# A change to a kernel

A Trainium2 kernel in raw Bass. Each change is traced through the code before it is run; then its result is given, and at the end why.

## The inputs

From the reference program:

~~~python
kernel_name = 'mk_vit_tower_d1_tok_img1024_r4_a7ff59'
~~~

The reference program's inputs, by name, type and shape:

~~~text
x: float32 [64, 3, 64, 64]
L0_tok_W1: float32 [768, 256]
L0_tok_b1: float32 [256]
L0_tok_W2: float32 [256, 256]
L0_tok_b2: float32 [256]
L0_attn_B_w: float32 [64, 256]
L0_attn_C_w: float32 [256, 64]
L0_attn_gate_w: float32 [256, 256]
L0_attn_gate_b: float32 [256]
L0_attn_log_decay: float32 [256]
L0_ffn_rW1: float32 [256, 512]
L0_ffn_rb1: float32 [512]
L0_ffn_rW2: float32 [512, 4]
L0_ffn_rb2: float32 [4]
L0_ffn_We1: float32 [4, 256, 1024]
L0_ffn_be1: float32 [4, 1024]
L0_ffn_We2: float32 [4, 1024, 256]
L0_ffn_be2: float32 [4, 256]
~~~

## The kernel

This version passes the check below. Parts that the changes do not touch are left out, as marked.

~~~python
import concourse.bass as bass
from concourse import mybir
TOKENS, D, KP, S, R, E, HID = 1024, 256, 768, 64, 512, 4, 1024
SEQ = 16
P = 128
G = TOKENS // P
GH = G // 2
HT = TOKENS // 2
DC, KC, RC, HC = D // P, KP // P, R // P, HID // P
TOPK = 2
NA = -(-(TOPK * HT - E * (P - 1)) // P)
NAP = NA + NA % 2
NT = NA + (TOPK * TOKENS - NA * P + E * (P - 1)) // P
TILE_BITS = P.bit_length() - 1
NTP = NT + 1
EPS = 1e-5
C_IDENT, C_IOTA, C_TRI, C_ONES = 0, 128, 256, 384
C_IOTA20 = 512
C_THR8 = C_IOTA20 + NTP
C_TOK1 = C_THR8 + G
C_PAD = C_TOK1 + G
C_ORDER = C_PAD + 1
C_RESET = C_ORDER + E * 2 * E
C_NEGHALF = C_RESET + E * G // 2
C_COLS = C_NEGHALF + G
V_B1, V_GB, V_LD, V_RB1, V_RW2 = 0, DC, 2 * DC, 3 * DC, 3 * DC + RC
V_COLS = V_RW2 + RC * E
def tower(nc, xT, w1, w2, b2, bw, cw, gw, rw1, rb2, we1, be1, we2, be2, vecs, consts, out):
    f32, f32r, i32 = mybir.dt.float32, mybir.dt.float32r, mybir.dt.int32
    ALU = mybir.AluOpType
    ACT = mybir.ActivationFunctionType
    AX = mybir.AxisListType
    BASE = 16512
    KB = 1024
    def place(name, shape, at, dt=f32):
        return nc.alloc_sbuf_tensor_at(name, [P] + shape, dt, offset=BASE + int(at * KB))
# ... lines 37 to 98 left out
    CH = 168.75
# ... lines 100 to 109 left out
    def row(at, *specs):
        for name, shape, dt in specs:
            size = 4
            for n in shape:
                size *= n
            yield place(name, shape, at, dt)
            at += -(-size // 32) / 32
# ... lines 117 to 124 left out
    RT = 152.75
# ... lines 126 to 145 left out
    xn_rows = nc.dram_tensor("xn_rows", [TOKENS, D], f32, kind="Internal").ap()
    bank = [nc.alloc_psum_tensor(f"bank{i}", [P, 512], f32) for i in range(8)]
    def sem(name):
        return nc.alloc_semaphore(name)
# ... lines 150 to 180 left out
    def half(k):
        return slice(k * HT, (k + 1) * HT)
    def rows(g):
        return slice(g * P, (g + 1) * P)
    def bf(ap):
        return ap.bitcast(f32)
    RB = (4, 5, 1)
    FULL = range(4, 18)
    with nc.Block() as block:
# ... lines 190 to 225 left out
            def inverse_deviation(n):
                k = n % 2
                pool.wait_ge(veps_ok, n + 1)
                nc.gpsimd.tensor_tensor(rstd[:, 4 * k:4 * k + 4], veps[:, 4 * k:4 * k + 4],
                                        cst[:, C_NEGHALF:C_NEGHALF + 4], ALU.pow).then_inc(rstd_ok, 1)
            def w1e_low(e, c):
                pool.wait_ge(w1e_hi_ok, DC * e + c + 1)
                nc.gpsimd.tensor_tensor(w1e_lo[:, e, c], w1e_raw[:, e, c], bf(w1e_hi[:, e, c]),
                                        ALU.subtract).then_inc(w1e_ok, 1)
            def w2e_low(e, part):
                s = slice(4 * part, 4 * part + 4)
                pool.wait_ge(w2e_hi_ok, 2 * e + part + 1)
                nc.gpsimd.tensor_tensor(w2e_lo[:, e, s], w2e_raw[:, e, s], bf(w2e_hi[:, e, s]),
                                        ALU.subtract).then_inc(w2e_ok, 1)
# ... lines 240 to 260 left out
            def gather(j):
                if j >= NT:
                    return
                if j >= 2:
                    pool.wait_ge(gathered[j % 2], 16 * (j // 2))
                    pool.wait_ge(xgT_done, j - 1)
                nc.gpsimd.indirect_dma_start(
                    out=xg[:, j % 2, :], out_offset=None, in_=xn_rows[:, :],
                    in_offset=bass.IndirectOffsetOnAxis(ap=gather_idx[:, j:j + 1], axis=0),
                ).then_inc(gathered[j % 2], 16)
# ... lines 271 to 299 left out
        def _(act):
            def hi_part(dst, src, done):
                nc.scalar.activation(dst, src, ACT.Copy).then_inc(done, 1)
            act.dma_start(vec[:, :], vecs[:, :]).then_inc(vec_in, 16)
            def table(i, fn):
                nc.scalar.activation(unused[:, i:i + 1], vec[:, 0:1], fn)
            def x_high(hf, k):
                n = hf * KC + k
                act.wait_ge(x_in[n], 32 if hf == 0 else 16)
                if hf == 0:
                    nc.scalar.activation(w1_hi[:, k, :], w1_raw[:, k, :], ACT.Copy)
                hi_part(x_hi[:, k, half(hf)], x_raw[:, k, half(hf)], x_hi_ok)
            def silu(k, oc):
                act.wait_ge(embed_done, k * DC + oc + 1)
                b = bank[k * DC + oc]
                nc.scalar.activation(h1_raw[:, oc, half(k)], b[:, :], ACT.Silu, bias=vec[:, V_B1 + oc:V_B1 + oc + 1])
                nc.scalar.activation(h1_hi[:, oc, half(k)], b[:, :], ACT.Silu,
                                     bias=vec[:, V_B1 + oc:V_B1 + oc + 1]).then_inc(silu_done, 1)
            def w1e_high(e, c):
                act.wait_ge(w1e_in[e], 16)
                hi_part(w1e_hi[:, e, c], w1e_raw[:, e, c], w1e_hi_ok)
            def w2e_high(e, part):
                s = slice(4 * part, 4 * part + 4)
                act.wait_ge(w2e_in[e], 16)
                hi_part(w2e_hi[:, e, s], w2e_raw[:, e, s], w2e_hi_ok)
            def normalise(n):
                act.wait_ge(shift_ok, n + 1)
                for g in range(4 * (n % 2) + 2, 4 * (n % 2) + 4):
                    nc.scalar.activation(xn[:, g, :], h[:, g, :], ACT.Identity, bias=shift[:, g:g + 1],
                                         scale=rstd[:, g:g + 1]).then_inc(xn_a_ok, 1)
            def xT_high(n):
                for c in range(DC):
                    act.wait_ge(xnT_done, n * DC + c + 1)
                    hi_part(xT_hi[:, c, half(n % 2)], bank[(n % 2) * DC + c][:, :], xT_hi_ok)
            def bu_high(k):
                act.wait_ge(bu_done, k + 1)
                hi_part(bu_hi[:, half(k)], bank[2 * k][:, :], bu_hi_ok)
            def gates(k, oc):
                act.wait_ge(gate_done, k * DC + oc + 1)
                nc.scalar.activation(gate[:, oc, half(k)], bank[4 + 2 * k + oc][:, :], ACT.Sigmoid,
                                     bias=vec[:, V_GB + oc:V_GB + oc + 1]).then_inc(gate_ok, 1)
            def router(n):
                rc = n % RC
                act.wait_ge(router_done, n + 1)
                if n == 2:
                    act.wait_ge(xn_stored[0], 16)
                if n >= 3:
                    act.wait_ge(rh_used, n - 2)
                for dst in (rh_raw[n % 3], rh_hi[n % 3]):
                    ins = nc.scalar.activation(dst[:, :], bank[RB[n % 3]][:, :], ACT.Gelu,
                                               bias=vec[:, V_RB1 + rc:V_RB1 + rc + 1])
                ins.then_inc(rh_hi_ok, 1)
# ... lines 352 to 364 left out
            x_high(1, 4)
            x_high(1, 5)
            act.wait_ge(mid_in, 96)
            hi_part(bw_st[:, :, 0:S], bw_raw[:, :, :], wsm_hi_ok)
            hi_part(gw_hi[:, :, :], gw_raw[:, :, :], wsm_hi_ok)
            hi_part(cw_hi[:, :], cw_raw[:, :], wsm_hi_ok)
            hi_part(rw2_st[:, :, 0:E], vec[:, V_RW2:V_RW2 + RC * E].rearrange("p (c e) -> p c e", e=E), wsm_hi_ok)
            hi_part(rw1_hi[:, :, :], rw1_raw[:, :, :], wsm_hi_ok)
            silu(1, 0)
            silu(1, 1)
            normalise(0)
            xT_high(0)
            table(1, ACT.Sigmoid)
            w1e_high(0, 0)
            bu_high(0)
            w1e_high(0, 1)
            gates(0, 0)
            gates(0, 1)
            w1e_high(1, 0)
            normalise(1)
            xT_high(1)
            w1e_high(1, 1)
            bu_high(1)
            w1e_high(2, 0)
            gates(1, 0)
            w1e_high(2, 1)
            gates(1, 1)
            table(2, ACT.Gelu)
            w1e_high(3, 0)
            normalise(2)
            w1e_high(3, 1)
            xT_high(2)
            w2e_high(0, 0)
            w2e_high(0, 1)
            w2e_high(1, 0)
            router(0)
            router(1)
            normalise(3)
            router(2)
            xT_high(3)
            router(3)
            act.wait_ge(rh_used, RC)
            nc.scalar.activation(logitsT[0][0:2 * E, :], bank[0][0:2 * E, :], ACT.Copy).then_inc(logitsT_ok, 1)
            router(4)
            router(5)
            router(6)
            router(7)
            w2e_high(1, 1)
            act.wait_ge(attn_ok, 2 * DC)
            w2e_high(2, 0)
            w2e_high(2, 1)
            act.wait_ge(rh_used, 2 * RC)
            nc.scalar.activation(logitsT[1][0:2 * E, :], bank[2][0:2 * E, :], ACT.Copy).then_inc(logitsT_ok, 1)
            table(3, ACT.Exp)
            act.wait_ge(shifted_ok, 2)
            nc.scalar.activation(ex[:, :, :], lg[:, :, :], ACT.Exp).then_inc(exp_ok, 1)
            act.wait_ge(h2_stored, 48)
            def xg_high(j, par):
                act.wait_ge(xgT_done, j + 1)
                hi_part(xg_hi[:, par], bank[3][:, 0:D].rearrange("p (c t) -> p c t", c=DC), xg_hi_ok)
            def gelu(j, par, first):
                for n in range(2):
                    act.wait_ge(hT_done, 2 * j + n + 1)
                    if not first and n == 0:
                        act.wait_ge(down_done, j - 1)
                    src = bank[6 + n][:, :].rearrange("p (c t) -> p c t", t=P)
                    nc.scalar.activation(hT_raw[:, par, 4 * n:4 * n + 4], src, ACT.Gelu)
                    nc.scalar.activation(hT_hi[:, par, 4 * n:4 * n + 4], src, ACT.Gelu).then_inc(gelu_ok, 1)
            def weigh(j, par, first):
                act.wait_ge(y_ok, j + 1)
                if not first:
                    act.wait_ge(scattered, 16 * (j - 1))
                nc.scalar.activation(y_w[:, par, :], y[:, par, :], ACT.Copy,
                                     scale=slot_w[:, bass.ds(j, 1)]).then_inc(yw_ok, 1)
            def step(i, par, lo=True):
                if lo or i + 1 < NT:
                    xg_high(i + 1, 1 - par)
                gelu(i - 1, 1 - par, False)
                weigh(i - 2, par, False)
            xg_high(0, 0)
            table(4, ACT.Gelu)
            w2e_high(3, 0)
            xg_high(1, 1)
            w2e_high(3, 1)
            xg_high(2, 0)
            gelu(0, 0, True)
            xg_high(3, 1)
            gelu(1, 1, True)
            act.wait_ge(idx_ok, 2)
            weigh(0, 0, True)
            xg_high(4, 0)
            gelu(2, 0, False)
            weigh(1, 1, True)
            with act.Fori(FULL.start, FULL.stop, 2) as i:
                step(i, 0)
                step(i + 1, 1)
            for i in range(FULL.stop, NT + 2):
                if i - 1 < NT:
                    gelu(i - 1, (i - 1) % 2, False)
                weigh(i - 2, i % 2, False)
        @block.vector
        def _(dve):
            steps = [0]
            V = nc.vector
            def then(ins):
                steps[0] += 1
                ins.then_inc(dve_step, 1)
                dve.wait_ge(dve_step, steps[0])
            def lo_part(dst, src, hi, done):
                V.tensor_tensor(dst, src, bf(hi), ALU.subtract).then_inc(done, 1)
            V.memset(zero[:, :], 0.0).then_inc(zero_ok, 1)
            then(V.memset(carry[:, :], 1.0))
            V.memset(carry[:, :].rearrange("p (b t) -> p b t", t=SEQ)[:, :, 0:1], 0.0)
            then(V.memset(powers[:, :, :], 1.0))
            def x_low(hf, k):
                dve.wait_ge(x_hi_ok, hf * KC + k + 1)
                if hf == 0:
                    V.tensor_tensor(w1_lo[:, k, :], w1_raw[:, k, :], bf(w1_hi[:, k, :]), ALU.subtract)
                lo_part(x_lo[:, k, half(hf)], x_raw[:, k, half(hf)], x_hi[:, k, half(hf)], x_ok)
            def h1_low(k):
                for oc in range(DC):
                    dve.wait_ge(silu_done, k * DC + oc + 1)
                    lo_part(h1_lo[:, oc, half(k)], h1_raw[:, oc, half(k)], h1_hi[:, oc, half(k)], h1_ok)
            def normalise(n, meanwhile=None):
                k = n % 2
                gs = range(4 * k, 4 * k + 4)
                for g in gs:
                    last = V.bn_stats(stats[:, g, :], h[:, g, :])
                then(last)
                for g in gs:
                    last = V.bn_aggr(mv[:, g, :], stats[:, g, :])
                then(last)
                V.tensor_scalar(veps[:, 4 * k:4 * k + 4], mv[:, 4 * k:4 * k + 4, 1], EPS, None,
                                ALU.add).then_inc(veps_ok, 1)
                if meanwhile:
                    meanwhile()
                dve.wait_ge(rstd_ok, n + 1)
                V.scalar_tensor_tensor(shift[:, 4 * k:4 * k + 4], mv[:, 4 * k:4 * k + 4, 0], -1.0,
                                       rstd[:, 4 * k:4 * k + 4], ALU.mult, ALU.mult).then_inc(shift_ok, 1)
                for g in gs[0:2]:
                    V.tensor_scalar(xn[:, g, :], h[:, g, :], mv[:, g, 0:1], rstd[:, g:g + 1], ALU.subtract,
                                    ALU.mult).then_inc(xn_v_ok, 1)
            def xT_low(n):
                k = n % 2
                for c in range(DC):
                    dve.wait_ge(xT_hi_ok, n * DC + c + 1)
                    lo_part(xT_lo[:, c, half(k)], bank[k * DC + c][:, :], xT_hi[:, c, half(k)], xT_ok)
            def embedded(k):
                for g in range(4 * k, 4 * k + 4):
                    dve.wait_ge(tok_done, g + 1)
                    V.tensor_tensor(h[:, g, :], bank[4 + g % 4][:, 0:D], b2_bc[:, :], ALU.add).then_inc(h_ok, 1)
                dve.wait_ge(h_ok, 4 * (k + 1))
            def bu_low(k):
                dve.wait_ge(bu_hi_ok, k + 1)
                lo_part(bu_lo[:, half(k)], bank[2 * k][:, :], bu_hi[:, half(k)], bu_ok)
            def attend_sum(k, oc):
                n = k * DC + oc
                dve.wait_ge(c_done, n + 1)
                sv = scan_out[:, oc, half(k)].rearrange("p (b t) -> p b t", t=SEQ)
                then(V.tensor_tensor(sv, bank[2 * k + 1 - oc][:, :].rearrange("p (b t) -> p b t", t=SEQ),
                                     powers[:, oc, :].unsqueeze(1).broadcast_to([P, HT // SEQ, SEQ]), ALU.mult))
                then(V.tensor_tensor_scan(scan_out[:, oc, half(k)], carry[:, :], scan_out[:, oc, half(k)], 0.0,
                                          ALU.mult, ALU.add))
            def attend_gate(k, oc):
                n = k * DC + oc
                gv = gate[:, oc, half(k)].rearrange("p (b t) -> p b t", t=SEQ)
                sv = scan_out[:, oc, half(k)].rearrange("p (b t) -> p b t", t=SEQ)
                dve.wait_ge(gate_ok, n + 1)
                V.tensor_tensor(gv[:, :, 1:SEQ], gv[:, :, 1:SEQ], sv[:, :, 0:SEQ - 1], ALU.mult)
                V.memset(gv[:, :, 0:1], 0.0).then_inc(attn_ok, 1)
            def attend(k, oc):
                attend_sum(k, oc)
                attend_gate(k, oc)
            def residual(k):
                for b in range(2 * k, 2 * k + 2):
                    dve.wait_ge(attnT_done, b + 1)
                    pair = h[:, 2 * b:2 * b + 2, :].rearrange("p g n -> p (g n)")
                    V.tensor_tensor(pair, bank[4 + b][:, :], pair, ALU.add).then_inc(h2_ok, 1)
                dve.wait_ge(h2_ok, 2 * (k + 1))
            def rh_low(n):
                dve.wait_ge(rh_hi_ok, n + 1)
                lo_part(rh_lo[n % 3][:, :], rh_raw[n % 3][:, :], rh_hi[n % 3][:, :], rh_ok)
# ... lines 547 to 586 left out
            def mark(ins):
                steps[0] += 1
                ins.then_inc(dve_step, 1)
                return steps[0]
            def up(ap, n):
                return ap.unsqueeze(2).broadcast_to([P, ap.shape[1], n])
            def lead(ap, n):
                return ap.unsqueeze(1).broadcast_to([P, n, ap.shape[1]])
            def ge(ap):
                return ap.rearrange("p e g -> p g e")
            def flat(ap):
                return ap.rearrange("p e g -> p (e g)")
            def choose(k):
                s = slice(4 * k, 4 * k + 4)
                n = 4
                dve.wait_ge(logits_done, k + 1)
                parts = bank[(6, 2)[k]][:, 0:G * 2 * E].rearrange("p (g e) -> p g e", e=2 * E)[:, s]
                then(V.tensor_tensor(lg[:, s, :], parts[:, :, 0:E], lead(rb2_bc[:, :], n), ALU.add))
                then(V.tensor_tensor(lg[:, s, :], parts[:, :, E:2 * E], lg[:, s, :], ALU.add))
                pj = lg[:, s, :].unsqueeze(2).broadcast_to([P, n, E, E])
                pe_ = lg[:, s, :].unsqueeze(3).broadcast_to([P, n, E, E])
                V.tensor_tensor(beats[:, s, :, 0, :], pj, pe_, ALU.is_gt)
                compared = mark(V.tensor_tensor(beats[:, s, :, 1, :], pj, pe_, ALU.is_ge))
                topped = mark(V.tensor_reduce(lmax[:, s], lg[:, s, :], AX.X, ALU.max))
                dve.wait_ge(dve_step, compared)
                b4 = beats[:, s, :, :, :].rearrange("p g e k j -> p g (e k j)")
                masked = mark(V.tensor_tensor(b4, b4, lead(cst[:, C_ORDER:C_ORDER + 2 * E * E], n), ALU.mult))
                dve.wait_ge(dve_step, topped)
                V.tensor_tensor(lg[:, s, :], lg[:, s, :], up(lmax[:, s], E), ALU.subtract).then_inc(shifted_ok, 1)
                dve.wait_ge(dve_step, masked)
                then(V.tensor_reduce(rank[:, s, :], beats[:, s, :, :, :].rearrange("p g e k j -> p g e (k j)"), AX.X,
                                     ALU.add))
                then(V.tensor_scalar(ge(mask[:, k]), rank[:, s, :], TOPK - 0.5, None, ALU.is_lt))
            def count_up(k, done):
                V.tensor_tensor_scan(flat(incl[:, k]), cst[:, C_RESET:C_RESET + E * GH], flat(mask[:, k]), 0.0, ALU.mult,
                                     ALU.add).then_inc(done, 1)
            def first_positions():
                dve.wait_ge(counts_a_done, 1)
                low, total = bank[7][:, 0:E], bank[7][:, E:2 * E]
                counted = mark(V.tensor_tensor(full_a[:, :, :], up(total, GH), lead(cst[:, C_THR8 + 1:C_THR8 + 1 + GH], E),
                                               ALU.is_ge))
                ranked = mark(V.tensor_tensor(rank_a[:, :, :], incl[:, 0], up(low, GH), ALU.add))
                V.tensor_copy(count_a[:, :], total)
                V.memset(first[:, 0:1], 0.0)
                dve.wait_ge(dve_step, counted)
                then(V.tensor_reduce(nfull[:, :], full_a[:, :, :], AX.X, ALU.add))
                summed = mark(V.tensor_tensor_scan(first[:, 1:E], cst[:, C_ONES:C_ONES + E - 1], nfull[:, 0:E - 1], 0.0,
                                                   ALU.mult, ALU.add))
                dve.wait_ge(dve_step, ranked)
                inside = mark(V.scalar_tensor_tensor(in_a[:, :, :], up(nfull[:, :], GH), float(P), rank_a[:, :, :],
                                                     ALU.mult, ALU.is_ge))
                dve.wait_ge(dve_step, summed)
                placed = mark(V.scalar_tensor_tensor(pos_a[:, :, :], up(first[:, :], GH), float(P), rank_a[:, :, :],
                                                     ALU.mult, ALU.add))
                dve.wait_ge(dve_step, inside)
                then(V.tensor_tensor(in_a[:, :, :], in_a[:, :, :], mask[:, 0], ALU.mult))
                dve.wait_ge(dve_step, placed)
                then(V.tensor_tensor(sel_a[:, :, :], in_a[:, :, :], pos_a[:, :, :], ALU.mult))
            def first_slots():
                V.tensor_reduce(top_a[:, 1, :], ge(sel_a[:, :, :]), AX.X, ALU.max)
                then(V.tensor_reduce(top_a[:, 0, :], ge(sel_a[:, :, :]), AX.X, ALU.add))
                then(V.tensor_tensor(top_a[:, 0, :], top_a[:, 0, :], top_a[:, 1, :], ALU.subtract))
                then(V.tensor_scalar(slot_a[:, :], top_a[:, :, :].rearrange("p a g -> p (a g)"), -1.0, None, ALU.add))
                V.tensor_scalar(hi_a[:, :], slot_a[:, :], TILE_BITS, None, ALU.logical_shift_right)
                then(V.tensor_scalar(lo_a[:, :], slot_a[:, :], P - 1, None, ALU.bitwise_and))
                then(V.tensor_tensor(ohhi_a[:, :, :], up(hi_a[:, :], NAP), lead(cst[:, C_IOTA20:C_IOTA20 + NAP], 2 * GH),
                                     ALU.is_equal))
                V.tensor_tensor(tabrhs_a[:, :, :].rearrange("p (a g) j -> p a g j", a=2),
                                ohhi_a[:, :, :].rearrange("p (a g) j -> p a g j", a=2),
                                cst[:, C_TOK1:C_TOK1 + GH].unsqueeze(1).unsqueeze(3).broadcast_to([P, 2, GH, NAP]),
                                ALU.mult)
                rh_low(6)
                dve.wait_ge(h2_stored, 32)
                for a in range(2):
                    s = slice(a * GH, (a + 1) * GH)
                    V.tensor_tensor(ohlo_a[:, s, :], lead(cst[:, C_IOTA:C_IOTA + P], GH), up(lo_a[:, s], P),
                                    ALU.is_equal).then_inc(onehot_a_ok, 1)
            def first_tiles():
                rh_low(7)
                then(V.tensor_tensor(reach_a[:, :, :], up(cst[:, C_IOTA20:C_IOTA20 + NA], E - 1),
                                     lead(first[:, 1:E], NA), ALU.is_ge))
                then(V.tensor_reduce(ef_a[:, :], reach_a[:, :, :], AX.X, ALU.add))
                V.tensor_copy(e_of_tile[:, 0:NA], ef_a[:, :]).then_inc(emap_a_ok, 1)
                dve.wait_ge(table_a_done, 1)
                for idx in (gather_idx, scatter_idx):
                    V.tensor_scalar(idx[:, 0:NA], bank[0][:, 0:NA], -1.0, None, ALU.add).then_inc(idx_a_ok, 1)
            def second_positions():
                dve.wait_ge(exp_ok, 1)
                then(V.tensor_reduce(lsum[:, :], ex[:, :, :], AX.X, ALU.add))
                then(V.reciprocal(lrec[:, :], lsum[:, :]))
                V.tensor_tensor(pr[:, :, :], ex[:, :, :], up(lrec[:, :], E), ALU.mult)
                V.memset(start[:, 0:1], 0.0)
                then(V.tensor_scalar(taken[:, :], first[:, :], -1.0, float(NA), ALU.mult, ALU.add))
                then(V.scalar_tensor_tensor(taken[:, :], taken[:, :], 0.0, nfull[:, :], ALU.max, ALU.min))
                dve.wait_ge(counts_done, 1)
                low, total = bank[2][:, 0:E], bank[2][:, E:2 * E]
                then(V.tensor_tensor(full[:, :, :], up(total, G), lead(cst[:, C_THR8:C_THR8 + G], E), ALU.is_gt))
                then(V.tensor_reduce(ntile[:, :], full[:, :, :], AX.X, ALU.add))
                then(V.tensor_tensor(left[:, :], ntile[:, :], taken[:, :], ALU.subtract))
                then(V.tensor_tensor_scan(start[:, 1:E], cst[:, C_ONES:C_ONES + E - 1], left[:, 0:E - 1], 0.0, ALU.mult,
                                          ALU.add))
                then(V.tensor_tensor(shiftb[:, :], start[:, :], taken[:, :], ALU.subtract))
                then(V.tensor_scalar(shiftb[:, :], shiftb[:, :], float(P), float(P * NA), ALU.mult, ALU.add))
                V.scalar_tensor_tensor(fix[:, :], first[:, :], float(P), shiftb[:, :], ALU.mult, ALU.subtract)
                V.scalar_tensor_tensor(fixed[:, :, :], up(taken[:, :], GH), float(P), rank_a[:, :, :], ALU.mult, ALU.is_ge)
                V.tensor_tensor(pos[:, 0], rank_a[:, :, :], up(shiftb[:, :], GH), ALU.add)
                then(V.tensor_tensor(base[:, :], low, count_a[:, :], ALU.add))
                V.tensor_tensor(fixed[:, :, :], fixed[:, :, :], up(fix[:, :], GH), ALU.mult)
                then(V.tensor_tensor(base[:, :], base[:, :], shiftb[:, :], ALU.add))
                V.tensor_tensor(pos[:, 0], pos[:, 0], fixed[:, :, :], ALU.add)
                then(V.tensor_tensor(pos[:, 1], incl[:, 1], up(base[:, :], GH), ALU.add))
                allf = "p h e g -> p (h e g)"
                then(V.tensor_tensor(selpos[:, :, :, :].rearrange(allf), pos[:, :, :, :].rearrange(allf),
                                     mask[:, :, :, :].rearrange(allf), ALU.mult))
            w2f = w2s[:, :, :].rearrange("p a g -> p (a g)")
            def second_slots():
                byg = "p h e g -> p h g e"
                top2 = pos2[:, 1, :].rearrange("p (h g) -> p h g", h=2)
                V.tensor_reduce(top2, selpos[:, :, :, :].rearrange(byg), AX.X, ALU.max)
                then(V.tensor_reduce(psum2[:, :, :], selpos[:, :, :, :].rearrange(byg), AX.X, ALU.add))
                V.tensor_tensor(isb[:, :, :, :], selpos[:, :, :, :],
                                top2.unsqueeze(2).broadcast_to([P, 2, E, GH]), ALU.is_equal)
                then(V.tensor_tensor(pos2[:, 0, :], psum2[:, :, :].rearrange("p h g -> p (h g)"), pos2[:, 1, :],
                                     ALU.subtract))
                V.tensor_tensor(isa[:, :, :, :], mask[:, :, :, :], isb[:, :, :, :], ALU.subtract)
                then(V.tensor_scalar(slot_no[:, :], pos2[:, :, :].rearrange("p a g -> p (a g)"), -1.0, None, ALU.add))
                prob = pr[:, :, :].rearrange("p (h g) e -> p h e g", h=2)
                V.tensor_scalar(hi2[:, :], slot_no[:, :], TILE_BITS, None, ALU.logical_shift_right)
                V.tensor_scalar(lo2[:, :], slot_no[:, :], P - 1, None, ALU.bitwise_and)
                V.tensor_tensor(isb[:, :, :, :], isb[:, :, :, :], prob, ALU.mult)
                then(V.tensor_tensor(isa[:, :, :, :], isa[:, :, :, :], prob, ALU.mult))
                for a, side in enumerate((isa, isb)):
                    last = V.tensor_reduce(w2s[:, a, :].rearrange("p (h g) -> p h g", h=2),
                                           side[:, :, :, :].rearrange(byg), AX.X, ALU.add)
                then(last)
                V.tensor_tensor(oh_hi[:, :, :], up(hi2[:, :], NTP), lead(cst[:, C_IOTA20:C_IOTA20 + NTP], 2 * G),
                                ALU.is_equal)
                then(V.tensor_copy(vals[:, :, 1].bitcast(f32r), w2f))
                V.tensor_tensor(vals[:, :, 2], w2f, vals[:, :, 1], ALU.subtract).then_inc(vals_ok, 1)
            def second_lanes(q):
                s = slice(q * G // 2, (q + 1) * G // 2)
                V.tensor_tensor(oh_lo[:, s, :], lead(cst[:, C_IOTA:C_IOTA + P], G // 2), up(lo2[:, s], P),
                                ALU.is_equal).then_inc(onehot_ok, 1)
            def second_map():
                then(V.tensor_scalar(start[:, :], start[:, :], float(NA), None, ALU.add))
                then(V.tensor_tensor(reach[:, :, :], up(cst[:, C_IOTA20:C_IOTA20 + NTP], E - 1),
                                     lead(start[:, 1:E], NTP), ALU.is_ge))
                then(V.tensor_reduce(e_f[:, :], reach[:, :, :], AX.X, ALU.add))
                V.tensor_copy(e_of_tile[:, NA:NTP], e_f[:, NA:NTP]).then_inc(emap_ok, 1)
            def second_tiles():
                dve.wait_ge(table_done, 1)
                then(V.tensor_copy(tab[:, :, :], bank[2][:, 0:3 * NTP].rearrange("p (k j) -> p k j", k=3)))
                V.tensor_scalar(gather_idx[:, NA:NTP], tab[:, 0, NA:NTP], -1.0, 0.0, ALU.add, ALU.max).then_inc(idx_ok, 1)
                V.tensor_tensor(slot_w[:, :], tab[:, 1, :], tab[:, 2, :], ALU.add).then_inc(idx_ok, 1)
                then(V.tensor_scalar(padz[:, :], tab[:, 0, :], 0.0, cst[:, C_PAD:C_PAD + 1], ALU.is_equal, ALU.mult))
                V.scalar_tensor_tensor(scatter_idx[:, NA:NTP], tab[:, 0, NA:NTP], -1.0, padz[:, NA:NTP], ALU.add,
                                       ALU.add).then_inc(idx_ok, 1)
            normalise(3, lambda: (rh_low(0), rh_low(1)))
            rh_low(2)
            xT_low(3)
            rh_low(3)
            choose(0)
            count_up(0, mask_a_ok)
            rh_low(4)
            first_positions()
            rh_low(5)
            first_slots()
            first_tiles()
            dve.wait_ge(be_in, 32)
            dve.wait_ge(emap_a_ok, 1)
            dve.wait_ge(xn_stored[1], 16)
            def evacuate(i, par, first):
                e = dve.value_load(e_of_tile[0:1, bass.ds(i, 1)], min_val=0, max_val=E - 1)
                for n in range(2):
                    dve.wait_ge(up_done, 2 * i + n + 1)
                    if not first:
                        dve.wait_ge(hT_done, 2 * i - 3 + n)
                    V.tensor_tensor(hpre[:, par, n * 512:(n + 1) * 512], bank[4 + n][:, :],
                                    be1_bc[:, bass.ds(e, 1), n * 512:(n + 1) * 512].squeeze(1), ALU.add).then_inc(hpre_ok, 1)
                    if isinstance(i, int) and i == 0 and n == 0:
                        xg_low(1, 1)
            def xg_low(j, par):
                dve.wait_ge(xg_hi_ok, j + 1)
                lo_part(xg_lo[:, par], bank[3][:, 0:D].rearrange("p (c t) -> p c t", c=DC), xg_hi[:, par], xg_ok)
            def split(j, par):
                for n in range(2):
                    dve.wait_ge(gelu_ok, 2 * j + n + 1)
                    s = slice(4 * n, 4 * n + 4)
                    lo_part(hT_lo[:, par, s], hT_raw[:, par, s], hT_hi[:, par, s], hT_ok)
            def result(j, par, first):
                e = dve.value_load(e_of_tile[0:1, bass.ds(j, 1)], min_val=0, max_val=E - 1)
                dve.wait_ge(down_done, j + 1)
                if not first:
                    dve.wait_ge(yw_ok, j - 1)
                V.tensor_tensor(y[:, par, :], bank[par][:, 0:D],
                                be2_bc[:, bass.ds(e, 1), :].squeeze(1), ALU.add).then_inc(y_ok, 1)
            def step(i, par):
                evacuate(i, par, False)
                xg_low(i + 1, 1 - par)
                split(i - 1, 1 - par)
                result(i - 2, par, False)
            choose(1)
            count_up(1, mask_ok)
            xg_low(0, 0)
            second_positions()
            evacuate(0, 0, True)
            second_slots()
            evacuate(1, 1, True)
            xg_low(2, 0)
            second_lanes(0)
            second_lanes(1)
            split(0, 0)
            evacuate(2, 0, False)
            xg_low(3, 1)
            second_lanes(2)
            second_lanes(3)
            split(1, 1)
            result(0, 0, True)
            second_map()
            second_tiles()
            evacuate(3, 1, False)
            xg_low(4, 0)
            split(2, 0)
            result(1, 1, True)
            with dve.Fori(FULL.start, FULL.stop, 2) as i:
                step(i, 0)
                step(i + 1, 1)
            for i in range(FULL.stop, NT + 2):
                if i < NT:
                    evacuate(i, i % 2, False)
                if i - 1 < NT:
                    split(i - 1, (i - 1) % 2)
                result(i - 2, i % 2, False)
        @block.tensor
        def _(pe):
            T = nc.tensor
            def three(dst, st_hi, st_lo, mv_hi, mv_lo, first, last):
                T.matmul(dst, st_hi, mv_hi, start=first, stop=False)
                T.matmul(dst, st_hi, mv_lo, start=False, stop=False)
                return T.matmul(dst, st_lo, mv_hi, start=False, stop=last)
            def keep_warm(count, b=7):
                z = zero[:, :].bitcast(mybir.dt.bfloat16)
                for _ in range(count):
                    T.matmul(bank[b][:, :], z[:, 0:P], z, start=True, stop=True)
            def embed(hf, k):
                x = slice(hf * HT, (hf + 1) * HT)
                pe.wait_ge(x_hi_ok, hf * KC + k + 1)
                for oc in range(DC):
                    T.matmul(bank[hf * DC + oc][:, :], w1_hi[:, k, oc * P:(oc + 1) * P], x_hi[:, k, x], start=k == 0,
                             stop=False)
                pe.wait_ge(x_ok, hf * KC + k + 1)
                for oc in range(DC):
                    o = slice(oc * P, (oc + 1) * P)
                    T.matmul(bank[hf * DC + oc][:, :], w1_hi[:, k, o], x_lo[:, k, x], start=False, stop=False)
                    ins = T.matmul(bank[hf * DC + oc][:, :], w1_lo[:, k, o], x_hi[:, k, x], start=False,
                                   stop=k == KC - 1)
                    if k == KC - 1:
                        ins.then_inc(embed_done, 1)
            def second_layer(k):
                for g in range(4 * k, 4 * k + 4):
                    pe.wait_ge(h1_ok, DC * (k + 1))
                    if g >= 4:
                        pe.wait_ge(h_ok, g - 3)
                    for c in range(DC):
                        ins = three(bank[4 + g % 4][:, 0:D], h1_hi[:, c, rows(g)], h1_lo[:, c, rows(g)],
                                    w2_hi[:, c, :], w2_lo[:, c, :], c == 0, c == DC - 1)
                    ins.then_inc(tok_done, 1)
            def transpose_xn(n):
                k = n % 2
                for c in range(DC):
                    for g in range(4 * k, 4 * k + 4):
                        if g % 4 < 2:
                            pe.wait_ge(xn_v_ok, 2 * n + g % 4 + 1)
                        else:
                            pe.wait_ge(xn_a_ok, 2 * n + g % 4 - 1)
                        ins = T.transpose(bank[k * DC + c][:, rows(g % 4)], xn[:, g, c * P:(c + 1) * P], ident)
                    ins.then_inc(xnT_done, 1)
            def b_proj(k):
                pe.wait_ge(xT_ok, DC * (k + 1))
                dst = bank[2 * k][:, :]
                for c in range(DC):
                    T.matmul(dst, bw_st[:, c, :], xT_hi[:, c, half(k)], start=c == 0, stop=False)
                for c in range(DC):
                    ins = T.matmul(dst, bw_st[:, c, :], xT_lo[:, c, half(k)], start=False, stop=c == DC - 1)
                ins.then_inc(bu_done, 1)
            def gate_proj(k, oc):
                o = slice(oc * P, (oc + 1) * P)
                pe.wait_ge(h_ok, 5 + 2 * k + oc)
                for c in range(DC):
                    ins = three(bank[4 + 2 * k + oc][:, :], gw_hi[:, c, o], gw_lo[:, c, o],
                                xT_hi[:, c, half(k)], xT_lo[:, c, half(k)], c == 0, c == DC - 1)
                ins.then_inc(gate_done, 1)
            def c_proj(k):
                pe.wait_ge(bu_ok, k + 1)
                for oc in range(DC):
                    o = slice(oc * P, (oc + 1) * P)
                    three(bank[2 * k + 1 - oc][:, :], cw_hi[:, o], cw_lo[:, o], bu_hi[:, half(k)], bu_lo[:, half(k)],
                          True, True).then_inc(c_done, 1)
            def turn_back(k):
                pe.wait_ge(attn_ok, DC * (k + 1))
                for g in range(4 * k, 4 * k + 4):
                    for c in range(DC):
                        ins = T.transpose(bank[4 + g // 2][:, (g % 2) * D + c * P:(g % 2) * D + (c + 1) * P],
                                          gate[:, c, rows(g)], ident)
                    if g % 2 == 1:
                        ins.then_inc(attnT_done, 1)
            def logits(n):
                k, rc = divmod(n, RC)
                pe.wait_ge(rh_ok, n + 1)
                T.matmul(bank[2 * k][0:2 * E, :], rw2_st[:, rc, :], rh_hi[n % 3][:, :], start=rc == 0, stop=False)
                T.matmul(bank[2 * k][0:2 * E, :], rw2_st[:, rc, :], rh_lo[n % 3][:, :], start=False,
                         stop=rc == RC - 1).then_inc(rh_used, 1)
# ... lines 899 to 912 left out
            def turn_logits(k):
                pe.wait_ge(logitsT_ok, k + 1)
                pe.wait_ge(h2_ok, G // 2)
                for g in range(4 * k, 4 * k + 4):
                    ins = T.transpose(bank[(6, 2)[k]][:, g * 2 * E:(g + 1) * 2 * E], logitsT[k][0:2 * E, rows(g % 4)],
                                      cst[0:2 * E, C_IDENT:C_IDENT + 2 * E])
                ins.then_inc(logits_done, 1)
# ... lines 920 to 966 left out
            pe.wait_ge(mask_a_ok, 1)
            T.matmul(bank[7][:, 0:E], cst[:, C_TRI:C_TRI + P], incl[:, 0, :, GH - 1], start=True, stop=True)
            T.matmul(bank[7][:, E:2 * E], cst[:, C_ONES:C_ONES + P], incl[:, 0, :, GH - 1], start=True,
                     stop=True).then_inc(counts_a_done, 1)
            logits(4)
            keep_warm(12, 3)
            logits(5)
            keep_warm(8, 3)
            logits(6)
            for a in range(2 * GH):
                pe.wait_ge(onehot_a_ok, a // GH + 1)
                ins = T.matmul(bank[0][:, 0:NAP], ohlo_a[:, a, :], tabrhs_a[:, a, :], start=a == 0, stop=a == 2 * GH - 1)
            ins.then_inc(table_a_done, 1)
            logits(7)
            turn_logits(1)
            keep_warm(9, 3)
            def second_counts():
                pe.wait_ge(mask_ok, 1)
                T.matmul(bank[2][:, 0:E], cst[:, C_TRI:C_TRI + P], incl[:, 1, :, GH - 1], start=True, stop=True)
                T.matmul(bank[2][:, E:2 * E], cst[:, C_ONES:C_ONES + P], incl[:, 0, :, GH - 1], start=True, stop=False)
                T.matmul(bank[2][:, E:2 * E], cst[:, C_ONES:C_ONES + P], incl[:, 1, :, GH - 1], start=False,
                         stop=True).then_inc(counts_done, 1)
            def second_table():
                for a in range(2 * G):
                    pe.wait_ge(onehot_ok, 2 * a // G + 1)
                    pe.wait_ge(told_ok, a // G + 1)
                    ins = T.matmul(bank[2][:, 0:3 * NTP], oh_lo[:, a, :],
                                   tab_rhs[:, a].rearrange("p k j -> p (k j)"), start=a == 0, stop=a == 2 * G - 1)
                ins.then_inc(table_done, 1)
            def turn_in(j, par, count):
                pe.wait_ge(gathered[par], 16 * count)
                if not isinstance(j, int) or j >= 1:
                    pe.wait_ge(xg_ok, j)
                for c in range(DC):
                    ins = T.transpose(bank[3][:, c * P:(c + 1) * P], xg[:, par, c * P:(c + 1) * P], ident)
                ins.then_inc(xgT_done, 1)
            def up_proj(i, par, first):
                e = pe.value_load(e_of_tile[0:1, bass.ds(i, 1)], min_val=0, max_val=E - 1)
                pe.wait_ge(xg_ok, i + 1)
                for n in range(2):
                    if not first:
                        pe.wait_ge(hpre_ok, 2 * i - 1 + n)
                    hs = slice(n * 512, (n + 1) * 512)
                    for c in range(DC):
                        w_hi = w1e_hi[:, bass.ds(e, 1), c, hs].squeeze(1)
                        w_lo = w1e_lo[:, bass.ds(e, 1), c, hs].squeeze(1)
                        ins = three(bank[4 + n][:, :], xg_hi[:, par, c, :], xg_lo[:, par, c, :], w_hi, w_lo,
                                    c == 0, c == DC - 1)
                    ins.then_inc(up_done, 1)
                    if first and n == 0:
                        turn_in(1, 1, 1)
            def turn(j, par, first):
                for n in range(2):
                    pe.wait_ge(hpre_ok, 2 * j + n + 1)
                    if not first:
                        pe.wait_ge(gelu_ok, 2 * j - 1 + n)
                    for c in range(4):
                        hc = 4 * n + c
                        ins = T.transpose(bank[6 + n][:, rows(c)], hpre[:, par, hc * P:(hc + 1) * P], ident)
                    ins.then_inc(hT_done, 1)
            def down_proj(j, par, first):
                e = pe.value_load(e_of_tile[0:1, bass.ds(j, 1)], min_val=0, max_val=E - 1)
                if not first:
                    pe.wait_ge(y_ok, j - 1)
                for hc in range(HC):
                    if hc % 4 == 0:
                        pe.wait_ge(hT_ok, 2 * j + hc // 4 + 1)
                    w_hi = w2e_hi[:, bass.ds(e, 1), hc, :].squeeze(1)
                    w_lo = w2e_lo[:, bass.ds(e, 1), hc, :].squeeze(1)
                    ins = three(bank[par][:, 0:D], hT_hi[:, par, hc, :], hT_lo[:, par, hc, :], w_hi, w_lo,
                                hc == 0, hc == HC - 1)
                ins.then_inc(down_done, 1)
            pe.wait_ge(emap_a_ok, 1)
            turn_in(0, 0, 1)
            second_counts()
            keep_warm(5, 7)
            pe.wait_ge(w1e_ok, DC * E)
            for i in range(4):
                up_proj(i, i % 2, i == 0)
                if i >= 1:
                    turn_in(i + 1, (i + 1) % 2, (i + 1) // 2 + 1)
                if i >= 1:
                    turn(i - 1, (i - 1) % 2, i - 1 == 0)
                if i == 2:
                    pe.wait_ge(w2e_ok, 2 * E)
                if i >= 2:
                    down_proj(i - 2, i % 2, i - 2 < 2)
                if i == 2:
                    second_table()
            pe.wait_ge(emap_ok, 1)
            with pe.Fori(FULL.start // 2, FULL.stop // 2) as m:
                for par in range(2):
                    i = 2 * m + par
                    up_proj(i, par, False)
                    turn_in(i + 1, 1 - par, m + 1 + par)
                    turn(i - 1, 1 - par, False)
                    down_proj(i - 2, par, False)
            for i in range(FULL.stop, NT + 2):
                if i < NT:
                    up_proj(i, i % 2, False)
                if i - 1 < NT:
                    turn(i - 1, (i - 1) % 2, False)
                down_proj(i - 2, i % 2, False)
def kernel(**inputs):
    import numpy as np
    import concourse.bacc as bacc
    from concourse import mybir as mb
    from concourse.bass_utils import run_bass_kernel_spmd
    a = {k.replace("L0_", ""): np.asarray(v) for k, v in inputs.items()}
    gh = 4
    xT = a["x"].reshape(64, 3, gh, 16, gh, 16).transpose(1, 3, 5, 0, 2, 4).reshape(KC, P, TOKENS)
    def cols(v):
        return v.reshape(-1, P).T
    vecs = np.concatenate([cols(a["tok_b1"]), cols(a["attn_gate_b"]), cols(a["attn_log_decay"]), cols(a["ffn_rb1"]),
                           a["ffn_rW2"].reshape(RC, P, E).transpose(1, 0, 2).reshape(P, RC * E)], axis=1)
    p = np.arange(P)
    one = np.ones((P, 1))
    e = np.arange(E)
    consts = np.concatenate([
        np.eye(P), one * p, p[:, None] < p[None, :], np.ones((P, P)),
        one * np.arange(NTP), one * (P * np.arange(G)), p[:, None] + P * np.arange(G) + 1, p[:, None] + TOKENS + 1,
        one * np.stack([e[None, :] > e[:, None], e[None, :] < e[:, None]], axis=1).reshape(1, -1),
        one * (np.arange(E * G // 2) % (G // 2) != 0), np.full((P, G), -0.5)], axis=1).astype(np.float32)
    arrays = {
        "xT": xT, "w1": a["tok_W1"], "w2": a["tok_W2"], "b2": a["tok_b2"], "bw": a["attn_B_w"].T, "cw": a["attn_C_w"].T,
        "gw": a["attn_gate_w"].T, "rw1": a["ffn_rW1"], "rb2": a["ffn_rb2"], "we1": a["ffn_We1"], "be1": a["ffn_be1"],
        "we2": a["ffn_We2"], "be2": a["ffn_be2"], "vecs": vecs, "consts": consts,
    }
    arrays = {k: np.ascontiguousarray(v) for k, v in arrays.items()}
    nc = bacc.Bacc("TRN2", target_bir_lowering=False, num_devices=1)
    aps = {k: nc.dram_tensor(f"in_{k}", v.shape, mb.dt.from_np(v.dtype), kind="ExternalInput").ap()
           for k, v in arrays.items()}
    out = nc.dram_tensor("out_rows", (TOKENS + P, D), mb.dt.float32, kind="ExternalOutput").ap()
    tower(nc, *(aps[k] for k in arrays), out)
    r = run_bass_kernel_spmd(nc, [{f"in_{k}": v for k, v in arrays.items()}], core_ids=[0])
    return r.results[0]["out_rows"][:TOKENS].reshape(64, SEQ, D)
~~~

## The check

Each version is built for the chip and then run in the instruction-level simulator with its race detector on. The run must end, and the outputs must be finite and agree with the reference within bounds. A version can fail by a data race, a semaphore race, a deadlock, NaN or inf, wrong values, a read of memory that it has not written, or a refusal by the build. The simulator fills memory that was never written with NaN and refuses most reads of bytes that still belong to an earlier tile.

## Change 1, to the kernel above

~~~diff
--- before.py
+++ after.py
@@ -443,8 +443,8 @@
                 weigh(i - 2, par, False)
             xg_high(0, 0)
             table(4, ACT.Gelu)
+            xg_high(1, 1)
             w2e_high(3, 0)
-            xg_high(1, 1)
             w2e_high(3, 1)
             xg_high(2, 0)
             gelu(0, 0, True)
@@ -670,7 +670,7 @@
                 dve.wait_ge(table_a_done, 1)
                 for idx in (gather_idx, scatter_idx):
                     V.tensor_scalar(idx[:, 0:NA], bank[0][:, 0:NA], -1.0, None, ALU.add).then_inc(idx_a_ok, 1)
-            def second_positions():
+            def second_weights():
                 dve.wait_ge(exp_ok, 1)
                 then(V.tensor_reduce(lsum[:, :], ex[:, :, :], AX.X, ALU.add))
                 then(V.reciprocal(lrec[:, :], lsum[:, :]))
@@ -678,6 +678,7 @@
                 V.memset(start[:, 0:1], 0.0)
                 then(V.tensor_scalar(taken[:, :], first[:, :], -1.0, float(NA), ALU.mult, ALU.add))
                 then(V.scalar_tensor_tensor(taken[:, :], taken[:, :], 0.0, nfull[:, :], ALU.max, ALU.min))
+            def second_positions():
                 dve.wait_ge(counts_done, 1)
                 low, total = bank[2][:, 0:E], bank[2][:, E:2 * E]
                 then(V.tensor_tensor(full[:, :, :], up(total, G), lead(cst[:, C_THR8:C_THR8 + G], E), ALU.is_gt))
@@ -788,24 +789,25 @@
             choose(1)
             count_up(1, mask_ok)
             xg_low(0, 0)
+            second_weights()
+            evacuate(0, 0, True)
             second_positions()
-            evacuate(0, 0, True)
-            second_slots()
             evacuate(1, 1, True)
             xg_low(2, 0)
+            split(0, 0)
+            second_slots()
+            evacuate(2, 0, False)
+            xg_low(3, 1)
             second_lanes(0)
             second_lanes(1)
-            split(0, 0)
-            evacuate(2, 0, False)
-            xg_low(3, 1)
+            split(1, 1)
+            result(0, 0, True)
             second_lanes(2)
             second_lanes(3)
-            split(1, 1)
-            result(0, 0, True)
             second_map()
-            second_tiles()
             evacuate(3, 1, False)
             xg_low(4, 0)
+            second_tiles()
             split(2, 0)
             result(1, 1, True)
             with dve.Fori(FULL.start, FULL.stop, 2) as i:
@@ -1049,10 +1051,10 @@
                     turn(i - 1, (i - 1) % 2, i - 1 == 0)
                 if i == 2:
                     pe.wait_ge(w2e_ok, 2 * E)
+                if i == 3:
+                    second_table()
                 if i >= 2:
                     down_proj(i - 2, i % 2, i - 2 < 2)
-                if i == 2:
-                    second_table()
             pe.wait_ge(emap_ok, 1)
             with pe.Fori(FULL.start // 2, FULL.stop // 2) as m:
                 for par in range(2):
~~~

### Trace

1. Hunks.
- H1 (ACT): `xg_high(1, 1)` moves ahead of `w2e_high(3, 0)`; `xgT_done`, `xg_hi_ok`, `w2e_hi_ok`, bank 3.
- H2, H3 (DVE): the softmax, `start` memset and `taken` part of `second_positions` becomes `second_weights`; `exp_ok`, `counts_done`, bank 2.
- H4 (DVE): `second_positions`, `second_slots`, `second_lanes`, `second_tiles` each move later; `onehot_ok`, `vals_ok`, `table_done`, `idx_ok`, `emap_ok`, banks 2, 4, 5, 0.
- H5 (PE): `second_table()` moves from after `down_proj(0)` to before `down_proj(1)` in trip i=3; bank 2.

2. H1. `xg_high(1)` waits `xgT_done >= 2`, given by `turn_in(1, 1, 1)` inside `up_proj(0)`, which PE reaches after `pe.wait_ge(w1e_ok, DC * E)`. Does Pool need `w2e_hi_ok >= 7` before `gather(1)`? The Pool order is left out. Each semaphore keeps its own increment order, so counts are unchanged.

3. H2/H3. `second_weights` ends in `then(...)` on `taken`, so `second_positions` reads `taken` after completion. `pr` and the `start` memset precede that same `then`. The `value_load` of `e_of_tile` in `evacuate(0)` stays behind `dve.wait_ge(emap_a_ok, 1)`. No new buffer appears.

4. New PE order, with NA = ceil((1024 − 508)/128) = 5: `second_counts`; up0 (with `turn_in(1)`); up1, `turn_in(2)`, turn0; up2, `turn_in(3)`, turn1, down0; up3, `turn_in(4)`, turn2, `second_table`, down1.

5. Is there a cycle among the printed waits?
- up1 needs `xg_ok` 2 and `hpre_ok` 1, 2: `evacuate(0)`. `second_positions` needs only `counts_done` 1, already issued.
- `evacuate(1)` needs `up_done` 3, 4. `xg_low(2)` needs `xgT_done` 3 through ACT. `split(0)` needs `gelu_ok` 1, 2 from turn0, whose only wait is `hpre_ok` 1, 2.
- up2 needs `xg_ok` 3, `hpre_ok` 3, 4. `evacuate(2)` needs `up_done` 5, 6 and `hT_done` 1, 2. All precede.
- down0 needs `hT_ok` 1, 2 from `split(0)`; `result(0)` needs `down_done` 1.
- up3 needs `xg_ok` 4, `hpre_ok` 5, 6. `turn_in(4)` needs `gathered[0]` 48, `xg_ok` 4; j=4 < NA, so first-table indices.
- turn2 needs `hpre_ok` 5, 6 and `gelu_ok` 3, 4.
- `second_table` needs `onehot_ok` 1 to 4 (a=15: 30//8+1 = 4); the lanes come before `evacuate(3)`.
- `evacuate(3)` needs `up_done` 7, 8, `hT_done` 3, 4: issued before `second_table`.
- `xg_low(4, 0)` now precedes `second_tiles` and waits `xg_hi_ok >= 5`.

6. The last item. `xg_hi_ok` is raised only by `xg_high`; j = 0, 1, 2, 3 give 4, and `xg_high(4, 0)` gives 5. The ACT order is: `gelu(1, 1, True)`, `act.wait_ge(idx_ok, 2)`, `weigh(0, 0, True)`, `xg_high(4, 0)`. So ACT must pass `idx_ok >= 2` first. Who raises `idx_ok`? The printed increments are the three in `second_tiles` (`gather_idx`, `slot_w`, `scatter_idx`); `first_tiles` raises the separate `idx_a_ok`. The value 2 matches `slot_w`, which `weigh` reads as its scale. In the new DVE order: `evacuate(3, 1, False)`, `xg_low(4, 0)`, `second_tiles()`. DVE stops at `dve.wait_ge(xg_hi_ok, 5)` with the semaphore at 4, ACT stops at `act.wait_ge(idx_ok, 2)` with it at 0. The Trainium skill, PSUM — Partial Sum Buffer, states that the ScalarE and VectorE queues are strict FIFO, so neither engine steps past its wait. The old order had `second_tiles()` ahead of `xg_low(4, 0)`. The cycle is DVE → ACT → DVE on every schedule.

7. Does a race come earlier? Bank 2: `second_table` overwrites what `second_positions` reads; it waits `onehot_ok >= 1`, raised by `second_lanes(0)`, after the `then` steps that completed those reads. Bank 3: `turn_in(j)` waits `xg_ok >= j`, and `xg_low` waits on the ACT read first.

8. Same-engine reads. `second_lanes` reads `lo2`, written before a `then` in `second_slots`. `second_map` reads `start`, completed by `then` in `second_positions`. `second_slots` reads `selpos`, closed by the final `then`.

9. Could `oh_hi`, `oh_lo`, `vals` or `selpos` share bytes with `hT_*`, `hpre` or `y`, now that `split(0)`, `split(1)` and `result(0)` run earlier relative to them? The placement lines are left out, as are the Pool producer of `told_ok` and part of the router.

10. `told_ok` depends at the latest on `second_slots`, now ahead of `evacuate(2)`; a Pool-side stall would be of the same kind as step 6.

11. Weighing. The cycle of step 6 is certain from printed lines. The printed bank and buffer hand-overs before it are closed by their waits; an aliasing race is only possible. The run is expected to stop with DVE at `xg_hi_ok >= 5`, ACT at `idx_ok >= 2`, and PE then blocked at `xg_ok >= 5` in `up_proj(4)`: a deadlock.

Verdict before the run: it deadlocks (chance of passing: 2 in 100).

### Result

The version deadlocked.

~~~text
DeadlockException: Deadlock detected!
simulate(): machine quiescent with 13 timeline(s) still parked — deadlock:
  Core 0: DVE waits for ACT, ACT waits for DVE.
  The program has branches, so an instruction said to be still to come may never run.
  Core 0: DVE is stuck at I-1270 (TensorTensor, kernel.py:474): xg_hi_ok (Sem186) is 4 and must be >= 5. ACT I-668 (Activation, kernel.py:302) would add 1, but comes 2 instructions after I-665, where ACT is stuck; 2 more instructions would add to it.
  Core 0: ACT is stuck at I-665 (EventSemaphore, just before kernel.py:437): idx_ok (Sem178) is 0 and must be >= 2. DVE I-1274 (TensorScalarPtr, kernel.py:740) would add 1, but comes 2 instructions after I-1270
~~~

## Trying a fix

Step 6 found it. The message shows its two ends: DVE at I-1270 in `xg_low(4, 0)` with `xg_hi_ok` 4 of 5, and ACT at `idx_ok` 0 of 2 before `weigh(0, 0, True)`. `second_tiles()` must precede `xg_low(4, 0)`; it can still follow `evacuate(3, 1, False)`, whose waits need no table.

~~~diff
--- before.py
+++ after.py
@@ -807,6 +807,6 @@
             second_map()
             evacuate(3, 1, False)
+            second_tiles()
             xg_low(4, 0)
-            second_tiles()
             split(2, 0)
             result(1, 1, True)
~~~

`second_tiles` then waits only for `table_done`. PE reaches it after `turn_in(4)`, which needs `xg_ok` 4, and `turn(2)`, which needs `gelu_ok` 4; ACT raises that before its `idx_ok` wait. So ACT can issue `xg_high(4, 0)`. The left-out Pool order is the main risk: if it waits on `idx_ok` before `gather(4)`, PE stops at `turn_in(4)` ahead of `second_table`. An aliasing race in left-out placements is also possible. Passing is more likely than not. Chance of passing: 66 in 100.

The patched version passed the check.

The run confirms that `second_tiles()` ahead of `xg_low(4, 0)` ends the deadlock and that the feared stall of `gather(4)` did not occur; the forecast's Pool order was a guess at left-out lines. The patched version was not run on a chip. It cures the fault and gives up only the swap of those two calls. By the printed waits, moving `xg_high(4, 0)` above ACT's `idx_ok` wait is another place.

## Why change 1 failed

The rule comes from the code and from the Trainium skill, PSUM — Partial Sum Buffer: ScalarE and VectorE queues are strict FIFO, so an increment placed behind an unmet wait cannot fire until that wait is met.

ACT's order of the `idx_ok` wait ahead of `xg_high(4, 0)` was already the same in the original kernel. What protected it was DVE's order, in which `second_tiles()` ran before `xg_low(4, 0)`.

A chip would hang too, since neither wait can be met in any timing.

The trace in hindsight. Step 6 decided it, and the run bears it out.

Steps 2, 9 and 10 rested on left-out lines; step 10's "`told_ok` depends at the latest on `second_slots`" was a guess. Step 2's doubt is settled: `xg_hi_ok` reached 4, so Pool did not stall `gather(1)`. The patched version keeps the placements questioned in step 9 and completes `second_table`, which clears steps 9 and 10 in the simulator only. Step 11's PE stop at `xg_ok >= 5` is likely; the printed message does not name it.

To carry over. When a reorder on one engine moves a step that increments a semaphore to behind a wait, find the instruction that meets that wait and list the waits queued ahead of it on its engine. If one of them needs the moved increment, directly or through waits on further engines, the in-order queues block each other.
